# A change to a kernel

A Trainium2 kernel in raw Bass. Each change is traced through the code before it is run; then its result is given, and at the end why.

## The inputs

From the reference program:

~~~python
kernel_name = 'mk_seq_postln_d1_jaxref_r8_1ee1c7'
~~~

The reference program's inputs, by name, type and shape:

~~~text
L0_attn_x: float32 [16, 256, 128]
L0_attn_Wq: float32 [128, 128]
L0_attn_Wk: float32 [128, 128]
L0_attn_Wv: float32 [128, 128]
L0_attn_Wo: float32 [128, 128]
L0_attn_bo: float32 [128]
L0_ffn_ln1_g: float32 [128]
L0_ffn_ln1_b: float32 [128]
L0_ffn_ln2_g: float32 [128]
L0_ffn_ln2_b: float32 [128]
L0_ffn_wq: float32 [128, 128]
L0_ffn_bq: float32 [128]
L0_ffn_wk: float32 [128, 128]
L0_ffn_bk: float32 [128]
L0_ffn_wv: float32 [128, 128]
L0_ffn_bv: float32 [128]
L0_ffn_wo: float32 [128, 128]
L0_ffn_bo: float32 [128]
L0_ffn_gate_w: float32 [128, 8]
L0_ffn_gate_b: float32 [8]
L0_ffn_w1: float32 [8, 128, 512]
L0_ffn_b1: float32 [8, 512]
L0_ffn_w2: float32 [8, 512, 128]
L0_ffn_b2: float32 [8, 128]
~~~

## The kernel

This version passes the check below. Parts that the changes do not touch are left out, as marked.

~~~python
from contextlib import ExitStack
import concourse.bass as bass
from concourse import mybir
F32 = mybir.dt.float32
BF16 = mybir.dt.bfloat16
U32 = mybir.dt.uint32
I32 = mybir.dt.int32
ALU = mybir.AluOpType
ACT = mybir.ActivationFunctionType
AX = mybir.AxisListType
P = 128
B, S, D = 16, 256, 128
H, HD = 16, 8
HH = H // 2
BLK = S // P
JOBS = 2 * B
E, F = 8, 512
FC = F // P
TOK = B * S
# ... lines 20 to 23 left out
UNITS = (6, 8)
LATE_O = (5, 4)
EPS = 1e-5
SCALE = HD ** -0.5
# ... lines 28 to 36 stand in the diff
    return 0 if job < B else 1
def unit_base(job, layer):
    return job * (2 * UNITS[0]) if layer == 0 else job * (2 * UNITS[1]) - B * 2 * (UNITS[1] - UNITS[0])
def run_slots(eng, slot):
# ... lines 41 to 47 left out
    with eng.Fori(10, 14) as i:
        for par in range(2):
# ... lines 50 to 63 stand in the diff
    if not isinstance(value, int):
        eng.sem_inc(HOLDS[eng.engine], 1)
def is_job(k):
    return 0 <= k < JOBS
def seq_postln_kernel(nc, x, Wq, Wk, Wv, Wo, bo, ln1_g, ln1_b, ln2_g, ln2_b, wq, bq, wk, bk, wv, bv,
                      wo, bo1, gate_w, gate_b, w1, b1, w2, b2, out):
    with ExitStack() as ctx:
        def sb(name, shape, dt=F32):
            return ctx.enter_context(nc.sbuf_tensor(name, shape, dt))
        def psum(name, shape):
            return ctx.enter_context(nc.psum_tensor(name, shape, F32))
        def sem(name):
# ... lines 76 to 82 stand in the diff
        causal_b = sb("causal_b", [P, P], BF16)
# ... lines 84 to 90 stand in the diff
        bqk = sb("bqk", [P, 2])
        ln1 = sb("ln1", [P, 2])
        bv_all = sb("bv_all", [P, D])
        bo_all = sb("bo_all", [P, 2, D])
        ln2_all = sb("ln2_all", [P, 2, D])
# ... lines 96 to 102 stand in the diff
        b1_in = sb("b1_in", [E * FC, P])
        xin = sb("xin", [P, 2, BLK, D])
        xres = sb("xres", [P, 2, BLK, D])
        xhat = sb("xhat", [P, BLK, D])
# ... lines 107 to 116 left out
        probs = sb("probs", [P, 2, UNITS[1], 512])
# ... lines 118 to 136 left out
        hnT = sb("hnT", [P, S])
        logits = sb("logits", [P, BLK, E])
        top = sb("top", [P, BLK])
# ... lines 140 to 158 stand in the diff
        tT = sb("tT", [P, 3, D])
        wt = sb("wt", [P, 3, W_COLS])
        midT = sb("midT", [P, 3, F])
        resid = sb("resid", [P, 3, D])
        z = sb("z", [P, 3, D])
# ... lines 164 to 170 stand in the diff
        ps_exp = [psum(f"ps_exp{b}", [P, 512]) for b in range(2)]
        ps_acc = [psum(f"ps_acc{b}", [P, 512]) for b in range(2)]
        ps_mv = psum("ps_mv", [P, 512])
        ps_x = psum("ps_x", [P, 512])
        first_in = sem("first_in")
        consts_in = sem("consts_in")
        experts_in = sem("experts_in")
        biases_in = sem("biases_in")
# ... lines 179 to 184 left out
        rows_out = [sem(f"rows_out{p}") for p in range(2)]
        pads_out = sem("pads_out")
        trow_in = [sem(f"trow_in{p}") for p in range(6)]
        out_out = [sem(f"out_out{p}") for p in range(3)]
        consts_ready = sem("consts_ready")
        zeros_ready = sem("zeros_ready")
        b1_turned = sem("b1_turned")
        biases_ready = sem("biases_ready")
        max_scored = sem("max_scored")
        max_reduced = sem("max_reduced")
        exp_scored = sem("exp_scored")
        exp_done = sem("exp_done")
# ... lines 197 to 201 left out
        m_rows_ready = sem("m_rows_ready")
# ... lines 203 to 210 left out
        v_ready = sem("v_ready")
# ... lines 212 to 240 left out
        rank_step = sem("rank_step")
        base_moved = sem("base_moved")
        slots_ready = sem("slots_ready")
        plan_step = sem("plan_step")
        base_ready = sem("base_ready")
        plan_ready = sem("plan_ready")
        t_turned = sem("t_turned")
        tT_ready = sem("tT_ready")
        wt_ready = sem("wt_ready")
        resid_ready = sem("resid_ready")
        mid_scored = sem("mid_scored")
        midT_ready = sem("midT_ready")
        y_scored = sem("y_scored")
# ... lines 254 to 275 stand in the diff
                k, g, p = n + d, i + (par + d) // 2, (par + d) % 2
# ... lines 277 to 348 left out
            def slot(i, par, n):
# ... lines 350 to 355 left out
                if is_job(n + 2):
# ... lines 357 to 369 stand in the diff
                k, p = n + 1, (par + 1) % 2
                l = layer_of(k)
                r = 2 * p + hf
                done = unit_base(2 * i + par + 1, l) + hf * UNITS[l] + u
                bank = ps_max[u % 2]
                if u == 0:
                    pe.wait_ge(ops_in[r], 16 * LOAD_DMAS * (i + (par + 1) // 2 + 1))
                if not (k == 0 and hf == 0 and u < 2):
                    pe.wait_ge(max_reduced, done - 1)
# ... lines 379 to 389 left out
                else:
# ... lines 391 to 394 left out
                    last = nc.tensor.matmul(bank[:].rearrange("p (a s) -> p a s", a=4), ident_b[:],
                                            causal_b[:].unsqueeze(1).to_broadcast([P, 4, P]), start=False, stop=True,
                                            skip_group_check=True)
                last.then_inc(max_scored, 1)
            def exp_unit(i, par, n, hf, u):
                l = layer_of(n)
                r = 2 * par + hf
                done = unit_base(2 * i + par, l) + hf * UNITS[l] + u
                bank = ps_exp[u % 2]
                if u == 0:
                    pe.wait_ge(m_in[r], 16 * (i + 1))
                if not (n == 0 and hf == 0 and u < 2):
                    pe.wait_ge(exp_done, done - 1)
                if l == 1:
                    a, kb, w0, nw, q0 = u // 4, u // 2 % 2, 2 * (u % 2), 2, 0
                elif u % 3 < 2:
                    a, kb, w0, nw, q0 = u // 3, 0, 2 * (u % 3), 2, 0
# ... lines 412 to 419 left out
                last.then_inc(exp_scored, 1)
# ... lines 421 to 517 left out
            def gate(i, par, n):
# ... lines 519 to 522 left out
                last.then_inc(gated, 1)
            def rank(i, par, n):
# ... lines 525 to 527 left out
                nc.tensor.matmul(ps_x[:, 0:BLK * E], below_b[:], onehot_b[:].rearrange("p b e -> p (b e)"),
                                 start=True, stop=False, skip_group_check=True)
                nc.tensor.matmul(ps_x[:, E:BLK * E], ones_b[:], onehot_b[:, 0], start=False, stop=True, skip_group_check=True)
                for blk in range(BLK):
# ... lines 532 to 537 stand in the diff
                units = max(UNITS[layer_of(k)] for k in (n, n + 1) if is_job(k)) if is_job(n) or is_job(n + 1) else 8
                for u in range(units):
# ... lines 540 to 575 left out
                    if u == 6 and hf == 0 and is_job(n - 2) and layer_of(n - 2) == 1:
# ... lines 577 to 629 stand in the diff
                l = layer_of(n)
                job = 2 * i + par
                done = unit_base(job, l) + hf * UNITS[l] + u
                act.wait_ge(exp_scored, done + 1)
                if u == 0 and n >= 1:
                    act.wait_ge(pv_done, 2 * job - 2 + hf + 1)
                nc.scalar.activation(probs[:, hf, u], ps_exp[u % 2][:], ACT.Exp, scale=SCALE).then_inc(exp_done, 1)
            def load_expert(e):
                act.dma_start(w1_all[:, e * W_COLS:e * W_COLS + F], w1[e]).then_inc(experts_in, 16)
                act.dma_start(w2_sb[:, e * F:(e + 1) * F].rearrange("p (c h) -> p c h", c=FC),
                              w2[e].rearrange("(c p) h -> p c h", p=P)).then_inc(experts_in, 16)
            def copy_max(i, par, n, d, hf):
# ... lines 642 to 645 left out
                nc.scalar.activation(m_rows[:, hf], ps_mv[0:TERMS * HH * BLK, 0:P],
                                     ACT.Copy).then_inc(m_rows_ready, 1)
# ... lines 648 to 674 left out
            def copy_acc(i, par, n, d, hf):
# ... lines 676 to 680 left out
                nc.scalar.activation(oT[:, hf], ps_acc[hf][:, 0:S], ACT.Copy).then_inc(acc_copied, 1)
            def copy_ooT(i, par, n):
# ... lines 683 to 685 left out
                nc.scalar.activation(ooT[:], ps_acc[1][:, 0:S], ACT.Copy).then_inc(ooT_ready, 1)
            def copy_hnT(i, par, n):
                act.wait_ge(hn_turned, 2 * i + par - 1 - B)
# ... lines 689 to 694 stand in the diff
                        exp_unit(i, par, n, hf, u)
# ... lines 696 to 713 left out
                    if u == 5 and hf == 1 and is_job(n + 3):
# ... lines 715 to 759 stand in the diff
                k = n + 1
                l = layer_of(k)
                job = 2 * i + par + 1
                done = unit_base(job, l) + hf * UNITS[l] + u
                dve.wait_ge(max_scored, done + 1)
# ... lines 765 to 874 left out
            def route(i, par, n, step):
# ... lines 876 to 894 left out
                if step < 4:
                    ins.then_inc(route_step, 1)
                else:
                    if n - 3 >= B:
                        dve.wait_ge(rank_step, RANK_STEPS * job)
                    nc.vector.tensor_tensor(onehot_b[:], rev[:].unsqueeze(1).to_broadcast([P, BLK, E]),
                                            first[:].unsqueeze(2).to_broadcast([P, BLK, E]), ALU.is_equal).then_inc(onehot_ready, 1)
# ... lines 902 to 923 stand in the diff
            dve.wait_ge(zeros_ready, 1)
            for a in range(2):
                ins = nc.vector.memset(v_aug[:, :, :, a:H:2, 16 * a + HD:16 * a + HD + 1].rearrange("p j b h c -> p (j b) h c"), 1.0)
            ins.then_inc(zeros_ready, 1)
            def step(i, par, n, hf):
                routed = is_job(n - 2) and layer_of(n - 2) == 1
                for u in range(8):
# ... lines 931 to 947 left out
                    else:
# ... lines 949 to 960 left out
                        if u == 6 and is_job(n + 3):
# ... lines 962 to 967 stand in the diff
                    dve.wait_ge(consts_ready, CONST_STEPS)
                step(i, par, n, 0)
                step(i, par, n, 1)
# ... lines 971 to 1050 stand in the diff
                done = unit_base(2 * i + par, 0) + hf * UNITS[0] + u
                hold(pool, exp_done, done + 1)
# ... lines 1053 to 1108 left out
            def make_rows(i, par, n):
# ... lines 1110 to 1123 left out
                nc.gpsimd.tensor_tensor(yg[:], yn_rows[:], ln2_all[:, 0].unsqueeze(1).to_broadcast([P, BLK, D]),
                                        ALU.mult).then_inc(y_gained, 1)
                hold(pool, y_gained, job + 1)
                nc.gpsimd.tensor_tensor(rows[:, p, :, 0:D], yg[:], ln2_all[:, 1].unsqueeze(1).to_broadcast([P, BLK, D]),
                                        ALU.add).then_inc(rows_ready, 1)
            def scatter_rows(i, par, n):
                p = (par - 3) % 2
# ... lines 1131 to 1138 stand in the diff
                n_const[0] += 1
                hold(pool, consts_ready, n_const[0])
            made(nc.gpsimd.memset(ones_b[:], 1.0))
# ... lines 1142 to 1144 left out
            made(nc.gpsimd.affine_select(out=below_b[:], in_=ones_b[:], compare_op=ALU.is_gt, fill=0.0, base=0,
                                         pattern=[[1, P]], channel_multiplier=-1))
            made(nc.gpsimd.tensor_scalar(causal_b[:], below_b[:], MASKED, None, ALU.mult))
            made(nc.gpsimd.memset(zero_rows[:].bitcast(U32), 0))
# ... lines 1149 to 1160 stand in the diff
            nc.gpsimd.dma_start(b1_in[:], b1.rearrange("e (c f) -> (e c) f", f=P)).then_inc(biases_in, 16)
            nc.gpsimd.dma_start(b2_all[:], b2.partition_broadcast(P)).then_inc(biases_in, 16)
# ... lines 1163 to 1165 left out
            def step(i, par, n, hf):
                for u in range(8):
# ... lines 1168 to 1182 left out
                    if u == 4 and hf == 0 and is_job(n + 3) and layer_of(n + 3) == 1:
# ... lines 1184 to 1189 stand in the diff
                step(i, par, n, 0)
# ... lines 1191 to 1236 stand in the diff
_FEATURE_MAJOR = ('L0_attn_Wq', 'L0_attn_Wk', 'L0_ffn_wq', 'L0_ffn_bq', 'L0_ffn_wk', 'L0_ffn_bk')
# ... lines 1238 to 1259 left out
~~~

## The check

Each version is built for the chip and then run in the instruction-level simulator with its race detector on. The run must end, and the outputs must be finite and agree with the reference within bounds. A version can fail by a data race, a semaphore race, a deadlock, NaN or inf, wrong values, a read of memory that it has not written, or a refusal by the build. The simulator fills memory that was never written with NaN and refuses most reads of bytes that still belong to an earlier tile. The race detector takes semaphore waits and drains, with what follows from them, as order. Queue order serves between TensorE's matmuls and transposes, except in the row-tile case below; on another engine it does not order a compute instruction's write after an earlier compute instruction's read, whatever the distance. It also counts as data races, when nothing orders them, two engines on one PSUM bank and 32-partition quadrant, reads included; two matmuls from different row tiles of one tiling mode into one bank and quadrant; and two Pool instructions in which different Q7 cores both read or both write the same 16 partitions, the cores being counted from each operand's start partition. A wait on an engine's compute instruction covers its earlier compute instructions. Most reads of SBUF or PSUM bytes last written under another tensor's name are refused, padding included.

## Change 1, to the kernel above

~~~diff
--- before.py
+++ after.py
@@ -28,9 +28,11 @@
 MASKED = -3.0e38
 ROW = 2 * D + 4
 TOKEN_AT = 2 * D
-REGION = TOK + P
+JOBS_OF = (11, B - 11)
+REGION = tuple(n * S + P for n in JOBS_OF)
 W_COLS = F + FC + D
-TILES = TOK // P + E - 1
+TILES_OF = tuple(n * S // P + E - 1 for n in JOBS_OF)
+TILES = sum(TILES_OF)
 ONE_ONE = 0x3F803F80
 NOWHERE = 1 << 20
 def layer_of(job):
@@ -50,14 +52,21 @@
             slot(i, par, 20 + par)
     for n in range(28, 34):
         slot(n // 2, n % 2, n)
+TILE_UNITS = {(31, 0): (3, 4, 5, 6, 7), (31, 1): range(8), (32, 0): (0, 2, 3, 4, 5, 6), (32, 1): (0, 1, 2, 4),
+              (33, 0): (4, 5, 6, 7), (33, 1): (0, 1)}
+TILE_STEPS = {at: t - 2 for t, at in enumerate((n, hf, u) for (n, hf), units in TILE_UNITS.items() for u in units)}
+assert len(TILE_STEPS) == TILES_OF[0]
 def run_tiles(eng, first, end, step):
-    for t in range(first, 6):
+    loops = (TILES - 2 - 30) // 6
+    for t in range(first, 30):
         step(0, t)
-    with eng.Fori(0, 5) as i:
-        for t in range(6, 12):
+    with eng.Fori(0, loops) as i:
+        for t in range(30, 36):
             step(i, t)
-    for t in range(36, end):
+    for t in range(30 + 6 * loops, end):
         step(0, t)
+def phase_of(job):
+    return 0 if job < JOBS_OF[0] else 1
 HOLDS = {}
 def hold(eng, sem, value):
     eng.wait_ge(sem, value)
@@ -76,7 +85,7 @@
             return ctx.enter_context(nc.semaphore(name))
         parts_dram = nc.dram_tensor("parts_dram", [2, 2 * TERMS, HD, H, S], BF16).ap()
         x1_dram = nc.dram_tensor("x1_dram", [B, S, D], F32).ap()
-        rows_dram = nc.dram_tensor("rows_dram", [E * REGION + P, ROW], F32).ap()
+        rows_dram = [nc.dram_tensor(f"rows_dram{ph}", [E * REGION[ph] + P, ROW], F32).ap() for ph in range(2)]
         out_rows = out.rearrange("b s d -> (b s) d")
         ident = sb("ident", [P, P])
         ident_b = sb("ident_b", [P, P], BF16)
@@ -84,7 +93,6 @@
         below_b = sb("below_b", [P, P], BF16)
         ones_b = sb("ones_b", [P, P], BF16)
         zero_rows = sb("zero_rows", [TERMS, HH * S], BF16)
-        eps = sb("eps", [P, 1])
         minus_half = sb("minus_half", [P, BLK])
         w_in = sb("w_in", [P, 2, 3, D])
         w_out = sb("w_out", [P, 2, D])
@@ -96,7 +104,7 @@
         gate_w_sb = sb("gate_w_sb", [P, E])
         gate_b_all = sb("gate_b_all", [P, E])
         rev = sb("rev", [P, E])
-        region_at = sb("region_at", [P, E])
+        region_at = sb("region_at", [P, 2, E])
         w1_all = sb("w1_all", [P, E * W_COLS])
         w2_sb = sb("w2_sb", [P, E * FC * D])
         b2_all = sb("b2_all", [P, E, D])
@@ -140,19 +148,19 @@
         is_top = sb("is_top", [P, BLK, E])
         first = sb("first", [P, BLK])
         onehot_b = sb("onehot_b", [P, BLK, E], BF16)
-        base = sb("base", [P, E])
+        base = sb("base", [P, 2, E])
         at = sb("at", [P, BLK, E])
         slot_u = sb("slot_u", [P, 2, BLK], U32)
         pad_rows = sb("pad_rows", [P, ROW])
-        base_i = sb("base_i", [P, E], I32)
+        base_i = sb("base_i", [P, 2, E], I32)
         count_i = sb("count_i", [P, E], I32)
         passed_rows = sb("passed_rows", [P, E])
         ends = sb("ends", [P, 4, E])
-        tile_no = sb("tile_no", [P, TILES, E])
-        past = sb("past", [P, TILES, E])
+        tile_no = sb("tile_no", [P, TILES_OF[0], E])
+        past = sb("past", [P, TILES_OF[0], E])
         tile_e = sb("tile_e", [P, TILES])
         tile_row = sb("tile_row", [P, TILES])
-        row_terms = sb("row_terms", [P, TILES, E])
+        row_terms = sb("row_terms", [P, TILES_OF[0], E])
         tile_e_i = sb("tile_e_i", [P, TILES], I32)
         tile_row_i = sb("tile_row_i", [P, TILES], I32)
         trow = sb("trow", [P, 6, ROW])
@@ -164,7 +172,7 @@
         zst = sb("zst", [P, 3, 6])
         zmv = sb("zmv", [P, 3, 2])
         tokens = sb("tokens", [P, 6, 1], U32)
-        zsd = sb("zsd", [P, 3])
+        zve = sb("zve", [P, 3])
         zrstd = sb("zrstd", [P, 3])
         zout = sb("zout", [P, 3, D])
         ps_max = [psum(f"ps_max{b}", [P, 512]) for b in range(2)]
@@ -254,22 +262,23 @@
         z_ready = sem("z_ready")
         z_stats = sem("z_stats")
         z_moments = sem("z_moments")
-        z_sd = sem("z_sd")
+        z_var = sem("z_var")
         z_rstd = sem("z_rstd")
         z_out = sem("z_out")
         for e in (nc.vector, nc.gpsimd, nc.sync):
             HOLDS[e.engine] = sem(f"holds{len(HOLDS) % 3}")
         ROUTE_STEPS = 3
+        PLAN_STEPS = 10
         RANK_STEPS = 2
         N_CONSTS = 6 + 2 + 2 + 3 + 2 + 2
         CONST_STEPS = 19
         IDENT_STEPS = 3
         block = ctx.enter_context(nc.Block())
-        def pad_regions(eng, experts):
-            eng.wait_ge(base_ready, 1)
+        def pad_regions(eng, ph, experts):
+            eng.wait_ge(base_ready, ph + 1)
             for e in experts:
-                at_row = eng.value_load(base_i[0:1, e:e + 1], min_val=0, max_val=E * REGION)
-                eng.dma_start(rows_dram[bass.ds(at_row, P)], pad_rows[:]).then_inc(pads_out, 16)
+                at_row = eng.value_load(base_i[0:1, ph, e:e + 1], min_val=0, max_val=E * REGION[ph])
+                eng.dma_start(rows_dram[ph][bass.ds(at_row, P)], pad_rows[:]).then_inc(pads_out, 16)
         @block.sync
         def _(sp):
             def load_input(i, par, n, d):
@@ -357,13 +366,41 @@
                     store_parts(i, par, n, 2)
                 if is_job(n):
                     load_max(i, par, n, 0, 1)
+                if n == JOBS - 2:
+                    pad_regions(sp, 0, range(0, E, 2))
+                    pad_behind(0)
                 if is_job(n + 2):
                     load_ops(i, par, n, 2, 0)
                 if is_job(n + 1):
                     load_max(i, par, n, 1, 0)
                 if is_job(n - 1) and layer_of(n - 1) == 0:
                     store_x1(i, par, n)
+                if n == JOBS - 2:
+                    rows_complete(0)
+                    for t in range(3):
+                        load_t(0, t)
+            def load_t(i, t):
+                ph = 0 if t < TILES_OF[0] else 1
+                at_row = sp.value_load(tile_row_i[0:1, bass.ds(6 * i + t, 1)], min_val=0, max_val=E * REGION[ph])
+                if t >= 6:
+                    hold(sp, t_turned, 6 * i + t - 5)
+                    hold(sp, resid_ready, 6 * i + t - 5)
+                sp.dma_start(trow[:, t % 6], rows_dram[ph][bass.ds(at_row, P)]).then_inc(trow_in[t % 6], 16)
+            def rows_complete(ph):
+                sp.wait_ge(plan_ready, ph + 1)
+                for p in range(2):
+                    jobs = (sum(JOBS_OF[:ph + 1]) + 1 - p) // 2
+                    sp.wait_ge(rows_out[p], 32 * jobs)
+                sp.wait_ge(pads_out, 16 * (E + 1) * (ph + 1))
+            def pad_behind(ph):
+                sp.dma_start(rows_dram[ph][E * REGION[ph]:E * REGION[ph] + P], pad_rows[:]).then_inc(pads_out, 16)
             run_slots(sp, slot)
+            for t in range(3, TILES_OF[0]):
+                load_t(0, t)
+            pad_regions(sp, 1, range(0, E, 2))
+            pad_behind(1)
+            rows_complete(1)
+            run_tiles(sp, TILES_OF[0], TILES, load_t)
         @block.tensor
         def _(pe):
             def max_unit(i, par, n, hf, u):
@@ -532,6 +569,46 @@
                     last = nc.tensor.matmul(ps_x[:, BLK * E:(BLK + 1) * E], ones_b[:], onehot_b[:, blk],
                                             start=(blk == 0), stop=(blk == BLK - 1), skip_group_check=True)
                 last.then_inc(ranked, 1)
+            def turn_t(i, t):
+                pe.wait_ge(trow_in[t % 6], 16 * (i + t // 6 + 1))
+                if t >= 2:
+                    pe.wait_ge(tT_ready, 6 * i + t - 1)
+                nc.tensor.transpose(ps_mv[:, (2 + t % 2) * P:(3 + t % 2) * P], trow[:, t % 6, 0:D], ident[:]).then_inc(t_turned, 1)
+            def mid_t(i, t):
+                bank = ps_max[t % 2]
+                pe.wait_ge(tT_ready, 6 * i + t + 1)
+                pe.wait_ge(wt_ready, 6 * i + t + 1)
+                if t >= 2:
+                    pe.wait_ge(midT_ready, 6 * i + t - 1)
+                for c in range(FC):
+                    last = nc.tensor.matmul(bank[:, c * P:(c + 1) * P], wt[:, t % 3, c * P:(c + 1) * P], tT[:, t % 3],
+                                            start=True, stop=True, skip_group_check=True)
+                last.then_inc(mid_scored, 1)
+            def y_t(i, t, number):
+                to = ps_mv[:, (t % 2) * P:(t % 2 + 1) * P]
+                e = pe.value_load(tile_e_i[0:1, bass.ds(number, 1)], min_val=0, max_val=E - 1)
+                pe.wait_ge(midT_ready, 6 * i + t + 1)
+                if t >= 2:
+                    pe.wait_ge(z_ready, 6 * i + t - 1)
+                for c in range(FC):
+                    last = nc.tensor.matmul(to, midT[:, t % 3, c * P:(c + 1) * P],
+                                            w2_sb[:, bass.ds(e * F + c * D, D)], start=(c == 0), stop=(c == FC - 1),
+                                            skip_group_check=True)
+                last.then_inc(y_scored, 1)
+            def expert_step(i, t):
+                if t == -2:
+                    pe.wait_ge(experts_in, 16 * 2 * E)
+                    pe.wait_ge(max_reduced, unit_base(JOBS, 1))
+                    pe.wait_ge(m_rows_ready, 2 * JOBS)
+                    pe.wait_ge(v_ready, JOBS)
+                if t in (0, TILES_OF[0]):
+                    pe.wait_ge(plan_ready, 1 + t // TILES_OF[0])
+                if t + 2 < TILES:
+                    turn_t(i, t + 2)
+                if 0 <= t + 1 < TILES:
+                    mid_t(i, t + 1)
+                if 0 <= t:
+                    y_t(i, t, 6 * i + t)
             pe.wait_ge(consts_ready, IDENT_STEPS)
             pe.wait_ge(first_in, 32)
             def step(i, par, n, hf):
@@ -577,53 +654,20 @@
                         gate(i, par, n)
                     if u == 7 and hf == 1 and is_job(n - 2) and layer_of(n - 2) == 1:
                         rank(i, par, n)
+                    if (n, hf, u) in TILE_STEPS:
+                        expert_step(0, TILE_STEPS[n, hf, u])
             def slot(i, par, n):
                 if n == -1:
                     pe.wait_ge(consts_in, 16 * N_CONSTS)
                     pe.wait_ge(consts_ready, CONST_STEPS)
+                    pe.wait_ge(biases_in, 16 * 2)
+                    nc.tensor.transpose(ps_acc[0][:, 0:E * FC], b1_in[:], ident[0:E * FC, 0:E * FC]).then_inc(b1_turned, 1)
+                if n == 0:
+                    pe.wait_ge(biases_ready, 1)
                 step(i, par, n, 0)
                 step(i, par, n, 1)
             run_slots(pe, slot)
-            pe.wait_ge(biases_in, 16 * 2)
-            pe.wait_ge(slots_ready, B)
-            nc.tensor.transpose(ps_x[:, 0:E * FC], b1_in[:], ident[0:E * FC, 0:E * FC]).then_inc(b1_turned, 1)
-            pe.wait_ge(biases_ready, 1)
-            pe.wait_ge(plan_ready, 1)
-            pe.wait_ge(experts_in, 16 * 2 * E)
-            def turn_t(i, t):
-                pe.wait_ge(trow_in[t % 6], 16 * (i + t // 6 + 1))
-                if t >= 2:
-                    pe.wait_ge(tT_ready, 6 * i + t - 1)
-                nc.tensor.transpose((ps_x, ps_exp[1])[t % 2][:, 0:P], trow[:, t % 6, 0:D], ident[:]).then_inc(t_turned, 1)
-            def mid_t(i, t):
-                bank = (ps_max[0], ps_max[1], ps_exp[0])[t % 3]
-                pe.wait_ge(tT_ready, 6 * i + t + 1)
-                pe.wait_ge(wt_ready, 6 * i + t + 1)
-                if t >= 3:
-                    pe.wait_ge(midT_ready, 6 * i + t - 2)
-                for c in range(FC):
-                    last = nc.tensor.matmul(bank[:, c * P:(c + 1) * P], wt[:, t % 3, c * P:(c + 1) * P], tT[:, t % 3],
-                                            start=True, stop=True, skip_group_check=True)
-                last.then_inc(mid_scored, 1)
-            def y_t(i, t, number):
-                bank = (ps_mv, ps_acc[0], ps_acc[1])[t % 3]
-                e = pe.value_load(tile_e_i[0:1, bass.ds(number, 1)], min_val=0, max_val=E - 1)
-                pe.wait_ge(midT_ready, 6 * i + t + 1)
-                if t >= 3:
-                    pe.wait_ge(z_ready, 6 * i + t - 2)
-                for c in range(FC):
-                    last = nc.tensor.matmul(bank[:, 0:D], midT[:, t % 3, c * P:(c + 1) * P],
-                                            w2_sb[:, bass.ds(e * F + c * D, D)], start=(c == 0), stop=(c == FC - 1),
-                                            skip_group_check=True)
-                last.then_inc(y_scored, 1)
-            def expert_step(i, t):
-                if t + 2 < TILES:
-                    turn_t(i, t + 2)
-                if 0 <= t + 1 < TILES:
-                    mid_t(i, t + 1)
-                if 0 <= t:
-                    y_t(i, t, 6 * i + t)
-            run_tiles(pe, -2, TILES, expert_step)
+            run_tiles(pe, TILES_OF[0] - 2, TILES, expert_step)
         @block.scalar
         def _(act):
             def exp_unit(i, par, n, hf, u):
@@ -689,6 +733,25 @@
                 if n - 3 >= B:
                     act.wait_ge(gated, 2 * i + par - 2 - B)
                 nc.scalar.activation(hnT[:], ps_x[:, 0:S], ACT.Copy).then_inc(hnT_ready, 1)
+            def relu_mid(i, t):
+                bank = ps_max[t % 2]
+                act.wait_ge(mid_scored, 6 * i + t + 1)
+                if t >= 3:
+                    act.wait_ge(y_scored, 6 * i + t - 2)
+                for c in range(FC):
+                    ins = nc.scalar.activation(midT[:, t % 3, c * P:(c + 1) * P], bank[:, c * P:(c + 1) * P], ACT.Relu,
+                                               bias=wt[:, t % 3, F + c:F + c + 1])
+                ins.then_inc(midT_ready, 1)
+            def copy_tT(i, t):
+                act.wait_ge(t_turned, 6 * i + t + 1)
+                if t >= 3:
+                    act.wait_ge(mid_scored, 6 * i + t - 2)
+                nc.scalar.activation(tT[:, t % 3], ps_mv[:, (2 + t % 2) * P:(3 + t % 2) * P], ACT.Copy).then_inc(tT_ready, 1)
+            def expert_step(i, t):
+                if 0 <= t < TILES:
+                    relu_mid(i, t)
+                if t + 2 < TILES:
+                    copy_tT(i, t + 2)
             def step(i, par, n, hf):
                 for u in range(8):
                     if is_job(n) and u < UNITS[layer_of(n)]:
@@ -715,45 +778,24 @@
                         first_qk(i, par, n)
                     if u == 6 and hf == 1 and is_job(n + 3):
                         second_qk(i, par, n)
+                    if (n, hf, u) == (JOBS - 2, 0, 6):
+                        pad_regions(act, 0, range(1, E, 2))
+                    if (n, hf, u) in TILE_STEPS:
+                        expert_step(0, TILE_STEPS[n, hf, u])
             def slot(i, par, n):
+                if n == -1:
+                    by_expert = w1_all[:].rearrange("p (e w) -> p e w", e=E)
+                    act.wait_ge(b1_turned, 1)
+                    nc.scalar.activation(by_expert[:, :, F:F + FC], ps_acc[0][:, 0:E * FC].rearrange("p (e c) -> p e c", e=E),
+                                         ACT.Copy)
+                    nc.scalar.activation(by_expert[:, :, F + FC:W_COLS], b2_all[:], ACT.Copy).then_inc(biases_ready, 1)
                 if n == 0:
                     act.wait_ge(consts_in, 16 * N_CONSTS)
                 step(i, par, n, 0)
                 step(i, par, n, 1)
             run_slots(act, slot)
-            pad_regions(act, range(1, E, 2))
-            by_expert = w1_all[:].rearrange("p (e w) -> p e w", e=E)
-            act.wait_ge(b1_turned, 1)
-            nc.scalar.activation(by_expert[:, :, F:F + FC], ps_x[:, 0:E * FC].rearrange("p (e c) -> p e c", e=E), ACT.Copy)
-            nc.scalar.activation(by_expert[:, :, F + FC:W_COLS], b2_all[:], ACT.Copy).then_inc(biases_ready, 1)
-            def relu_mid(i, t):
-                bank = (ps_max[0], ps_max[1], ps_exp[0])[t % 3]
-                act.wait_ge(mid_scored, 6 * i + t + 1)
-                if t >= 3:
-                    act.wait_ge(y_scored, 6 * i + t - 2)
-                for c in range(FC):
-                    ins = nc.scalar.activation(midT[:, t % 3, c * P:(c + 1) * P], bank[:, c * P:(c + 1) * P], ACT.Relu,
-                                               bias=wt[:, t % 3, F + c:F + c + 1])
-                ins.then_inc(midT_ready, 1)
-            def copy_tT(i, t):
-                act.wait_ge(t_turned, 6 * i + t + 1)
-                if t >= 3:
-                    act.wait_ge(mid_scored, 6 * i + t - 2)
-                nc.scalar.activation(tT[:, t % 3], (ps_x, ps_exp[1])[t % 2][:, 0:P], ACT.Copy).then_inc(tT_ready, 1)
-            def deviation_t(i, t):
-                r = t % 3
-                act.wait_ge(z_moments, 6 * i + t + 1)
-                if t >= 3:
-                    act.wait_ge(z_rstd, 6 * i + t - 2)
-                nc.scalar.activation(zsd[:, r:r + 1], zmv[:, r, 1:2], ACT.Sqrt, bias=eps[:]).then_inc(z_sd, 1)
-            def expert_step(i, t):
-                if 0 <= t < TILES:
-                    relu_mid(i, t)
-                if t + 2 < TILES:
-                    copy_tT(i, t + 2)
-                if 0 <= t - 1:
-                    deviation_t(i, t - 1)
-            run_tiles(act, -2, TILES + 1, expert_step)
+            pad_regions(act, 1, range(1, E, 2))
+            run_tiles(act, TILES_OF[0] - 2, TILES, expert_step)
         @block.vector
         def _(dve):
             def reduce_unit(i, par, n, hf, u):
@@ -902,22 +944,129 @@
             def place(i, par, n, step):
                 job = 2 * i + par - 3 - B
                 p = (par - 3) % 2
+                ph = phase_of(n - 3 - B)
                 if step == 0:
                     dve.wait_ge(ranked, job + 1)
                     if n - 4 >= B:
                         dve.wait_ge(base_moved, job)
                     nc.vector.tensor_tensor(at[:], ps_x[:, 0:BLK * E].rearrange("p (b e) -> p b e", b=BLK),
-                                            base[:].unsqueeze(1).to_broadcast([P, BLK, E]), ALU.add).then_inc(rank_step, 1)
+                                            base[:, ph].unsqueeze(1).to_broadcast([P, BLK, E]), ALU.add).then_inc(rank_step, 1)
                 if step == 1:
                     dve.wait_ge(rank_step, RANK_STEPS * job + 1)
                     nc.vector.tensor_tensor(at[:], at[:], onehot_b[:], ALU.mult).then_inc(rank_step, 1)
-                    nc.vector.tensor_tensor(base[:], base[:], ps_x[:, BLK * E:(BLK + 1) * E], ALU.add).then_inc(base_moved, 1)
+                    nc.vector.tensor_tensor(base[:, ph], base[:, ph], ps_x[:, BLK * E:(BLK + 1) * E], ALU.add).then_inc(base_moved, 1)
                 if step == 2:
                     dve.wait_ge(rank_step, RANK_STEPS * job + 2)
                     if n - 5 >= B:
                         dve.wait_ge(rows_out[p], 32 * (i + (par - 3) // 2 - B // 2))
                     with nc.allow_low_precision(reason="whole numbers, one of them not zero"):
                         nc.vector.tensor_reduce(slot_u[:, p], at[:], AX.X, ALU.add).then_inc(slots_ready, 1)
+            def plan(ph, step):
+                n_tiles = TILES_OF[ph]
+                of = slice(ph * TILES_OF[0], ph * TILES_OF[0] + n_tiles)
+                per_tile = [P, n_tiles, E]
+                done = ph * PLAN_STEPS + step
+                if step == 0:
+                    dve.wait_ge(base_moved, sum(JOBS_OF[:ph + 1]))
+                    if ph == 1:
+                        dve.wait_ge(plan_ready, 1)
+                    nc.vector.tensor_copy(base_i[:, ph], base[:, ph]).then_inc(base_ready, 1)
+                    ins = nc.vector.scalar_tensor_tensor(out=count_i[:], in0=base[:, ph], scalar=float(P - 1),
+                                                         in1=region_at[:, ph], op0=ALU.add, op1=ALU.subtract)
+                else:
+                    dve.wait_ge(plan_step, done)
+                if step == 1:
+                    ins = nc.vector.tensor_scalar(count_i[:], count_i[:], 7, None, ALU.arith_shift_right)
+                if step == 2:
+                    ins = nc.vector.tensor_copy(ends[:, 0], count_i[:])
+                if step == 3:
+                    nc.vector.tensor_scalar(passed_rows[:], ends[:, 0], -float(P), float(REGION[ph]), ALU.mult, ALU.add)
+                if step in (3, 4, 5):
+                    t, by = step - 3, 1 << (step - 3)
+                    nc.vector.tensor_copy(ends[:, t + 1, 0:by], ends[:, t, 0:by])
+                    ins = nc.vector.tensor_tensor(ends[:, t + 1, by:E], ends[:, t, by:E], ends[:, t, 0:E - by], ALU.add)
+                if step == 6:
+                    ins = nc.vector.tensor_tensor(past[:, 0:n_tiles], tile_no[:, 0:n_tiles],
+                                                  ends[:, 3].unsqueeze(1).to_broadcast(per_tile), ALU.is_ge)
+                if step == 7:
+                    nc.vector.tensor_reduce(tile_e[:, of], past[:, 0:n_tiles], AX.X, ALU.add)
+                    ins = nc.vector.tensor_tensor(row_terms[:, 0:n_tiles], past[:, 0:n_tiles],
+                                                  passed_rows[:].unsqueeze(1).to_broadcast(per_tile), ALU.mult)
+                if step == 8:
+                    nc.vector.tensor_scalar(tile_e_i[:, of], tile_e[:, of], float(E - 1), None, ALU.min)
+                    ins = nc.vector.tensor_reduce(tile_row[:, of], row_terms[:, 0:n_tiles], AX.X, ALU.add)
+                if step == 9:
+                    ins = nc.vector.scalar_tensor_tensor(out=tile_row[:, of], in0=tile_no[:, 0:n_tiles, 0], scalar=float(P),
+                                                         in1=tile_row[:, of], op0=ALU.mult, op1=ALU.add)
+                if step < PLAN_STEPS:
+                    ins.then_inc(plan_step, 1)
+                else:
+                    nc.vector.tensor_scalar(tile_row_i[:, of], tile_row[:, of], float(E * REGION[ph]), None,
+                                            ALU.min).then_inc(plan_ready, 1)
+            def pick_expert(i, t, number):
+                if t in (0, TILES_OF[0]):
+                    dve.wait_ge(plan_ready, 1 + t // TILES_OF[0])
+                e = dve.value_load(tile_e_i[0:1, bass.ds(number, 1)], min_val=0, max_val=E - 1)
+                if t >= 3:
+                    dve.wait_ge(midT_ready, 6 * i + t - 2)
+                    dve.wait_ge(resid_ready, 6 * i + t - 2)
+                nc.vector.tensor_copy(wt[:, t % 3], w1_all[:, bass.ds(e * W_COLS, W_COLS)]).then_inc(wt_ready, 1)
+            def residual_t(i, t):
+                dve.wait_ge(trow_in[t % 6], 16 * (i + t // 6 + 1))
+                dve.wait_ge(wt_ready, 6 * i + t + 1)
+                if t >= 3:
+                    dve.wait_ge(z_ready, 6 * i + t - 2)
+                nc.vector.tensor_tensor(resid[:, t % 3], trow[:, t % 6, D:2 * D], wt[:, t % 3, F + FC:W_COLS], ALU.add)
+                if t >= 6:
+                    dve.wait_ge(out_out[t % 3], 16 * (2 * i + t // 3 - 1))
+                nc.vector.tensor_copy(tokens[:, t % 6],
+                                      trow[:, t % 6, TOKEN_AT:TOKEN_AT + 1].bitcast(U32)).then_inc(resid_ready, 1)
+            def add_t(i, t):
+                dve.wait_ge(y_scored, 6 * i + t + 1)
+                dve.wait_ge(resid_ready, 6 * i + t + 1)
+                if t >= 3:
+                    dve.wait_ge(z_out, 6 * i + t - 2)
+                nc.vector.tensor_tensor(z[:, t % 3], ps_mv[:, (t % 2) * P:(t % 2 + 1) * P], resid[:, t % 3],
+                                        ALU.add).then_inc(z_ready, 1)
+            def statistics_t(i, t):
+                dve.wait_ge(z_ready, 6 * i + t + 1)
+                if t >= 3:
+                    dve.wait_ge(z_moments, 6 * i + t - 2)
+                nc.vector.bn_stats(zst[:, t % 3], z[:, t % 3]).then_inc(z_stats, 1)
+            def mean_var_t(i, t):
+                hold(dve, z_stats, 6 * i + t + 1)
+                nc.vector.bn_aggr(zmv[:, t % 3], zst[:, t % 3]).then_inc(z_moments, 1)
+            def add_eps_t(i, t):
+                r = t % 3
+                dve.wait_ge(z_moments, 6 * i + t + 1)
+                if t >= 3:
+                    dve.wait_ge(z_rstd, 6 * i + t - 2)
+                nc.vector.tensor_scalar(zve[:, r:r + 1], zmv[:, r, 1:2], EPS, None, ALU.add).then_inc(z_var, 1)
+            def out_t(i, t):
+                r = t % 3
+                dve.wait_ge(z_rstd, 6 * i + t + 1)
+                if t >= 3:
+                    dve.wait_ge(out_out[r], 16 * (2 * i + t // 3))
+                nc.vector.tensor_scalar(zout[:, r], z[:, r], zmv[:, r, 0:1], zrstd[:, r:r + 1],
+                                        ALU.subtract, ALU.mult).then_inc(z_out, 1)
+            def expert_step(i, t):
+                if t == -2:
+                    dve.wait_ge(biases_ready, 1)
+                    dve.wait_ge(experts_in, 16 * 2 * E)
+                if 0 <= t - 1 < TILES:
+                    add_t(i, t - 1)
+                if -1 <= t and t + 1 < TILES:
+                    residual_t(i, t + 1)
+                if 0 <= t - 1 < TILES:
+                    statistics_t(i, t - 1)
+                if 0 <= t - 2:
+                    out_t(i, t - 2)
+                if 0 <= t - 1 < TILES:
+                    mean_var_t(i, t - 1)
+                if t + 2 < TILES:
+                    pick_expert(i, t + 2, 6 * i + t + 2)
+                if 0 <= t - 1 < TILES:
+                    add_eps_t(i, t - 1)
             for r in range(4):
                 nc.vector.memset(q_ops[:, r].rearrange("p h s -> p (h s)").bitcast(U32), 0)
             nc.vector.memset(v_aug[:], 0.0).then_inc(zeros_ready, 1)
@@ -962,6 +1111,10 @@
                             rest_qk(i, par, n)
                         if u < 4 and routed:
                             route(i, par, n, u + 1)
+                    if n == B + JOBS_OF[0] + 2 and 3 <= 8 * hf + u <= 3 + PLAN_STEPS:
+                        plan(0, 8 * hf + u - 3)
+                    if (n, hf, u) in TILE_STEPS:
+                        expert_step(0, TILE_STEPS[n, hf, u])
             def slot(i, par, n):
                 if n == 0:
                     dve.wait_ge(consts_in, 16 * N_CONSTS)
@@ -971,80 +1124,9 @@
             run_slots(dve, slot)
             for t in range(3):
                 place((JOBS + 2) // 2, 0, JOBS + 2, t)
-            plan = [0]
-            def chained(ins):
-                ins.then_inc(plan_step, 1)
-                plan[0] += 1
-                dve.wait_ge(plan_step, plan[0])
-            dve.wait_ge(slots_ready, B)
-            per_tile = [P, TILES, E]
-            nc.vector.tensor_copy(base_i[:], base[:]).then_inc(base_ready, 1)
-            chained(nc.vector.scalar_tensor_tensor(out=count_i[:], in0=base[:], scalar=float(P - 1), in1=region_at[:],
-                                                   op0=ALU.add, op1=ALU.subtract))
-            chained(nc.vector.tensor_scalar(count_i[:], count_i[:], 7, None, ALU.arith_shift_right))
-            chained(nc.vector.tensor_copy(ends[:, 0], count_i[:]))
-            nc.vector.tensor_scalar(passed_rows[:], ends[:, 0], -float(P), float(REGION), ALU.mult, ALU.add)
-            for t, by in enumerate((1, 2, 4)):
-                nc.vector.tensor_copy(ends[:, t + 1, 0:by], ends[:, t, 0:by])
-                chained(nc.vector.tensor_tensor(ends[:, t + 1, by:E], ends[:, t, by:E], ends[:, t, 0:E - by], ALU.add))
-            chained(nc.vector.tensor_tensor(past[:], tile_no[:], ends[:, 3].unsqueeze(1).to_broadcast(per_tile), ALU.is_ge))
-            nc.vector.tensor_reduce(tile_e[:], past[:], AX.X, ALU.add)
-            chained(nc.vector.tensor_tensor(row_terms[:], past[:], passed_rows[:].unsqueeze(1).to_broadcast(per_tile), ALU.mult))
-            nc.vector.tensor_scalar(tile_e_i[:], tile_e[:], float(E - 1), None, ALU.min)
-            chained(nc.vector.tensor_reduce(tile_row[:], row_terms[:], AX.X, ALU.add))
-            chained(nc.vector.scalar_tensor_tensor(out=tile_row[:], in0=tile_no[:, :, 0], scalar=float(P), in1=tile_row[:],
-                                                   op0=ALU.mult, op1=ALU.add))
-            nc.vector.tensor_scalar(tile_row_i[:], tile_row[:], float(E * REGION), None, ALU.min).then_inc(plan_ready, 1)
-            def pick_expert(i, t, number):
-                e = dve.value_load(tile_e_i[0:1, bass.ds(number, 1)], min_val=0, max_val=E - 1)
-                if t >= 3:
-                    dve.wait_ge(midT_ready, 6 * i + t - 2)
-                    dve.wait_ge(resid_ready, 6 * i + t - 2)
-                nc.vector.tensor_copy(wt[:, t % 3], w1_all[:, bass.ds(e * W_COLS, W_COLS)]).then_inc(wt_ready, 1)
-            def add_t(i, t):
-                dve.wait_ge(y_scored, 6 * i + t + 1)
-                dve.wait_ge(resid_ready, 6 * i + t + 1)
-                if t >= 3:
-                    dve.wait_ge(z_out, 6 * i + t - 2)
-                nc.vector.tensor_tensor(z[:, t % 3], (ps_mv, ps_acc[0], ps_acc[1])[t % 3][:, 0:D], resid[:, t % 3],
-                                        ALU.add).then_inc(z_ready, 1)
-            def statistics_t(i, t):
-                dve.wait_ge(z_ready, 6 * i + t + 1)
-                if t >= 3:
-                    dve.wait_ge(z_moments, 6 * i + t - 2)
-                nc.vector.bn_stats(zst[:, t % 3], z[:, t % 3]).then_inc(z_stats, 1)
-            def mean_var_t(i, t):
-                hold(dve, z_stats, 6 * i + t + 1)
-                nc.vector.bn_aggr(zmv[:, t % 3], zst[:, t % 3]).then_inc(z_moments, 1)
-            def invert_t(i, t):
-                r = t % 3
-                dve.wait_ge(z_sd, 6 * i + t + 1)
-                if t >= 3:
-                    dve.wait_ge(z_out, 6 * i + t - 2)
-                nc.vector.reciprocal(zrstd[:, r:r + 1], zsd[:, r:r + 1]).then_inc(z_rstd, 1)
-            def out_t(i, t):
-                r = t % 3
-                dve.wait_ge(z_rstd, 6 * i + t + 1)
-                if t >= 3:
-                    dve.wait_ge(out_out[r], 16 * (2 * i + t // 3))
-                nc.vector.tensor_scalar(zout[:, r], z[:, r], zmv[:, r, 0:1], zrstd[:, r:r + 1],
-                                        ALU.subtract, ALU.mult).then_inc(z_out, 1)
-            dve.wait_ge(biases_ready, 1)
-            dve.wait_ge(experts_in, 16 * 2 * E)
-            def expert_step(i, t):
-                if 0 <= t - 1 < TILES:
-                    add_t(i, t - 1)
-                if 0 <= t - 2:
-                    invert_t(i, t - 2)
-                if 0 <= t - 1 < TILES:
-                    statistics_t(i, t - 1)
-                if 0 <= t - 2:
-                    out_t(i, t - 2)
-                if 0 <= t - 1 < TILES:
-                    mean_var_t(i, t - 1)
-                if t + 2 < TILES:
-                    pick_expert(i, t + 2, 6 * i + t + 2)
-            run_tiles(dve, -2, TILES + 2, expert_step)
+            for t in range(PLAN_STEPS + 1):
+                plan(1, t)
+            run_tiles(dve, TILES_OF[0] - 2, TILES + 2, expert_step)
         @block.gpsimd
         def _(pool):
             def mask_unit(i, par, n, hf, u):
@@ -1131,8 +1213,23 @@
                 hold(pool, slots_ready, 2 * i + par - 2 - B)
                 for blk in range(BLK):
                     nc.gpsimd.indirect_dma_start(
-                        out=rows_dram, out_offset=bass.IndirectOffsetOnAxis(ap=slot_u[:, p, blk:blk + 1], axis=0),
+                        out=rows_dram[phase_of(n - 3 - B)], out_offset=bass.IndirectOffsetOnAxis(ap=slot_u[:, p, blk:blk + 1], axis=0),
                         in_=rows[:, p, blk, :], in_offset=None).then_inc(rows_out[p], 16)
+            def deviation_t(i, t):
+                r = t % 3
+                hold(pool, z_var, 6 * i + t + 1)
+                nc.gpsimd.tensor_tensor(zrstd[:, r:r + 1], zve[:, r:r + 1], minus_half[:, 0:1], ALU.pow).then_inc(z_rstd, 1)
+            def scatter_t(i, t):
+                r = t % 3
+                hold(pool, z_out, 6 * i + t + 1)
+                nc.gpsimd.indirect_dma_start(
+                    out=out_rows, out_offset=bass.IndirectOffsetOnAxis(ap=tokens[:, t % 6], axis=0),
+                    in_=zout[:, r], in_offset=None, bounds_check=TOK - 1, oob_is_err=False).then_inc(out_out[r], 16)
+            def expert_step(i, t):
+                if 0 <= t - 2:
+                    scatter_t(i, t - 2)
+                if 0 <= t - 1 < TILES:
+                    deviation_t(i, t - 1)
             n_const = [0]
             def made(ins):
                 ins.then_inc(consts_ready, 1)
@@ -1149,12 +1246,13 @@
             for r in range(4):
                 made(nc.gpsimd.memset(k_ops[:, r].rearrange("p h s -> p (h s)").bitcast(U32), ONE_ONE))
             made(nc.gpsimd.memset(minus_half[:], -0.5))
-            made(nc.gpsimd.memset(eps[:], EPS))
             made(nc.gpsimd.iota(rev[:], [[-1, E]], base=E, channel_multiplier=0, allow_small_or_imprecise_dtypes=True))
-            made(nc.gpsimd.iota(region_at[:], [[REGION, E]], base=0, channel_multiplier=0, allow_small_or_imprecise_dtypes=True))
+            for ph in range(2):
+                made(nc.gpsimd.iota(region_at[:, ph], [[REGION[ph], E]], base=0, channel_multiplier=0,
+                                    allow_small_or_imprecise_dtypes=True))
             made(nc.gpsimd.tensor_copy(base[:], region_at[:]))
             made(nc.gpsimd.iota(token_no[:], [[P, BLK]], base=0, channel_multiplier=1, allow_small_or_imprecise_dtypes=True))
-            made(nc.gpsimd.iota(tile_no[:], [[1, TILES], [0, E]], base=0, channel_multiplier=0, allow_small_or_imprecise_dtypes=True))
+            made(nc.gpsimd.iota(tile_no[:], [[1, TILES_OF[0]], [0, E]], base=0, channel_multiplier=0, allow_small_or_imprecise_dtypes=True))
             made(nc.gpsimd.memset(pad_rows[:], 0.0))
             made(nc.gpsimd.iota(pad_rows[:, TOKEN_AT:TOKEN_AT + 1].bitcast(I32), [[0, 1]], base=NOWHERE, channel_multiplier=0))
             assert n_const[0] == CONST_STEPS
@@ -1184,6 +1282,8 @@
                         normalise_input(i, par, n)
                     if u == 3 and hf == 0 and is_job(n - 3) and layer_of(n - 3) == 1:
                         scatter_rows(i, par, n)
+                    if (n, hf, u) in TILE_STEPS:
+                        expert_step(0, TILE_STEPS[n, hf, u])
             def slot(i, par, n):
                 if n == 0:
                     hold(pool, consts_in, 16 * N_CONSTS)
@@ -1191,46 +1291,9 @@
                 step(i, par, n, 1)
             run_slots(pool, slot)
             scatter_rows((JOBS + 2) // 2, 0, JOBS + 2)
-            def add_b2(i, t):
-                hold(pool, wt_ready, 6 * i + t + 1)
-                hold(pool, trow_in[t % 6], 16 * (i + t // 6 + 1))
-                if t >= 3:
-                    hold(pool, z_ready, 6 * i + t - 2)
-                if t >= 6:
-                    hold(pool, out_out[t % 3], 16 * (2 * i + t // 3 - 1))
-                nc.gpsimd.tensor_copy(tokens[:, t % 6], trow[:, t % 6, TOKEN_AT:TOKEN_AT + 1].bitcast(U32))
-                nc.gpsimd.tensor_tensor(resid[:, t % 3], trow[:, t % 6, D:2 * D], wt[:, t % 3, F + FC:W_COLS],
-                                        ALU.add).then_inc(resid_ready, 1)
-            def scatter_t(i, t):
-                r = t % 3
-                hold(pool, resid_ready, 6 * i + t + 1)
-                hold(pool, z_out, 6 * i + t + 1)
-                nc.gpsimd.indirect_dma_start(
-                    out=out_rows, out_offset=bass.IndirectOffsetOnAxis(ap=tokens[:, t % 6], axis=0),
-                    in_=zout[:, r], in_offset=None, bounds_check=TOK - 1, oob_is_err=False).then_inc(out_out[r], 16)
-            def expert_step(i, t):
-                if t + 1 < TILES:
-                    add_b2(i, t + 1)
-                if 0 <= t - 2:
-                    scatter_t(i, t - 2)
-            run_tiles(pool, -1, TILES + 2, expert_step)
+            run_tiles(pool, TILES_OF[0] - 2, TILES + 2, expert_step)
             for r in range(3):
-                hold(pool, out_out[r], 16 * TILES // 3)
-        @block.sync
-        def _(sp):
-            pad_regions(sp, range(0, E, 2))
-            sp.dma_start(rows_dram[E * REGION:E * REGION + P], pad_rows[:]).then_inc(pads_out, 16)
-            sp.wait_ge(plan_ready, 1)
-            for p in range(2):
-                sp.wait_ge(rows_out[p], 16 * B)
-            sp.wait_ge(pads_out, 16 * (E + 1))
-            def load_t(i, t):
-                at_row = sp.value_load(tile_row_i[0:1, bass.ds(6 * i + t, 1)], min_val=0, max_val=E * REGION)
-                if t >= 6:
-                    hold(sp, t_turned, 6 * i + t - 5)
-                    hold(sp, resid_ready, 6 * i + t - 5)
-                sp.dma_start(trow[:, t % 6], rows_dram[bass.ds(at_row, P)]).then_inc(trow_in[t % 6], 16)
-            run_tiles(sp, 0, TILES, load_t)
+                hold(pool, out_out[r], 16 * ((TILES + 2 - r) // 3))
 _INS = ['L0_attn_x', 'L0_attn_Wq', 'L0_attn_Wk', 'L0_attn_Wv', 'L0_attn_Wo', 'L0_attn_bo', 'L0_ffn_ln1_g', 'L0_ffn_ln1_b',
         'L0_ffn_ln2_g', 'L0_ffn_ln2_b', 'L0_ffn_wq', 'L0_ffn_bq', 'L0_ffn_wk', 'L0_ffn_bk', 'L0_ffn_wv', 'L0_ffn_bv',
         'L0_ffn_wo', 'L0_ffn_bo', 'L0_ffn_gate_w', 'L0_ffn_gate_b', 'L0_ffn_w1', 'L0_ffn_b1', 'L0_ffn_w2', 'L0_ffn_b2']
~~~

### Trace

**1. Diff, hunk by hunk.**
- Constants: `JOBS_OF` = (11, 5), `REGION` = (2944, 1408), `TILES_OF` = (29, 17), `TILES` = 46.
- `TILE_UNITS`/`TILE_STEPS` place tile steps in slots 31 to 33; `run_tiles` now breaks at 30; `phase_of` is new.
- `rows_dram` becomes two DRAM tensors; `eps` goes; `region_at`, `base`, `base_i` gain a phase index; `zsd` becomes `zve`, `z_sd` becomes `z_var`.
- `pad_regions` takes a phase. SP gets pads, `rows_complete` and `load_t` inside and after the slots.
- PE: `turn_t` moves to `ps_mv` columns 256:512, `y_t` to `ps_mv` columns 0:256, `mid_t` to `ps_max[t % 2]`. The b1 transpose moves to slot -1 in `ps_acc[0]`.
- ACT: `relu_mid` and `copy_tT` move; the Sqrt step goes; the bias packing moves to slot -1.
- DVE: stepwise `plan(ph, step)`, with `residual_t` and `add_eps_t` new. Pool: `deviation_t` by `ALU.pow`; `add_b2` goes.

**2. Counts.** `TILE_UNITS` holds 5+8+6+4+4+2 = 29 entries, so steps -2 to 26 run in the slots and `run_tiles` starts at 27. `loops` = (46-2-30)//6 = 2: unrolled 27..29, loop tiles 30..41, then from 42. The moduli 2, 3 and 6 survive the `6 * i` offset. In the loop's last trip t+2 = 43 < 46, so the static guards are right. The constants lose `eps` and gain one `region_at` iota, so 19 still holds. The final `out_out` waits are 16, 15 and 15 scatters, 46 in all.

**3. Can phase 0 be complete when SP loads tiles at n = 30?** Layer-1 jobs are slots 16..31; the eleventh is 26, placed at n = 29. `plan(0, ...)` runs at `n == B + JOBS_OF[0] + 2` = 29, positions 3 to 13, with base_moved >= 11. `rows_complete(0)` waits for rows_out 192 and 160. Could job 12's increments meet the 192? At n = 31, `place` waits for rows_out[0] >= 32*(15-1-8) = 192 before it writes the `slot_u` that job 12's scatter needs. That closes it.

**4. Can phase-1 pads meet the pads_out >= 144 wait?** ACT issues them after its slots, in which `copy_tT` waits for t_turned. PE's transpose waits for trow_in, and SP starts those loads only after its 144 wait. SP's own phase-1 pads come later in its queue. No ambiguity here.

**5. Does PE at (31,0,6) block SP?** Step 1 turns tile 3, which SP loads only after `run_slots`. The printed part of SP slot 31 asks for the job-31 maximum load. PE's t = -2 step already waited for m_rows_ready at 2*JOBS, so that load has its source. Slots 32 and 33 have no job to load in the printed lines. Part of SP's slot is left out; the printed part shows no cycle.

**6. Statistics buffers.** `deviation_t(t)` rewrites `zrstd[r]`, which `out_t(t-3)` read. Pool waits for z_var t+1; its producer `add_eps_t(t)` is in step t+1, after `out_t(t-3)` of step t-1, and a wait covers earlier DVE work. `bn_aggr(t)` over `zmv[r]` follows `hold(dve, z_stats, ...)`, which covers that `out_t` as well. `tokens` of tile 6 waits for out_out[0] >= 16, tile 0's scatter. `zve` waits for z_rstd. Each is ordered.

**7. The moved bias work.** In slot -1 PE waits for biases_in 32 and consts_ready, then transposes into `ps_acc[0]`; ACT waits for b1_turned. PE waits for biases_ready at n == 0. ACT writes columns F.. of each expert while the expert loads write columns 0..F, so the bytes are disjoint.

**8. What does `ps_mv` now hold?** `ps_mv = psum("ps_mv", [P, 512])` in fp32 is 512 * 4 = 2048 bytes per partition, one bank. The Trainium skill's PSUM page says that any two engines among TensorE, ScalarE and VectorE on one bank and 32-partition quadrant collide, even at disjoint columns, reads included. All accesses here cover all 128 partitions. PE writes `ps_mv[:, (2 + t % 2) * P:...]` and `ps_mv[:, (t % 2) * P:...]`, ACT reads the former and DVE the latter. Previously the two transpose parities used `ps_x` and `ps_exp[1]`, and y used `ps_mv`, `ps_acc[0]` and `ps_acc[1]`, all separate banks.

**9. First trips.** At t = -2 PE runs `turn_t(0)` into columns 256:384, increment t_turned to 1. ACT waits for 1 and runs `copy_tT(0)`. At t = -1 PE runs `turn_t(1)`; its `if t >= 2` wait is skipped. It writes columns 384:512 while `copy_tT(0)` may be reading the bank. Does something between order them? The exp unit at u = 4 asks exp_done for units 0..2 only, while ACT's copy follows unit 3. Some attention lines are left out, so a second case without them is needed.

**10. Middle trip, outside the slots.** Take step t = 30 of `run_tiles`, i = 0.
- PE: `turn_t(32)` after tT_ready >= 31; `mid_t(31)` after tT_ready >= 32; `y_t(30)` after midT_ready >= 31.
- ACT: `relu_mid(30)` brings midT_ready to 31; then `copy_tT(32)` waits for t_turned >= 33 and mid_scored >= 30.

`y_t(30)` writes `ps_mv` columns 0:128 as soon as `relu_mid(30)` is done. `copy_tT(32)` reads `ps_mv` columns 256:384 right after the same `relu_mid(30)`. Does PE wait for `copy_tT(32)` before `y_t(30)`? That needs tT_ready 33; the largest value PE has waited for is 32. Does ACT wait for `y_t(30)`? y_scored enters `relu_mid` as 6i+t-2 only, here 28. Neither direction is ordered.

**11. DVE side.** `add_t(30)` waits for y_scored >= 31 and reads columns 0:128. PE next issues `turn_t(33)`, waiting for tT_ready >= 32 and for no z_ready, so it writes the same bank under that read. `y_t(31)` waits only for z_ready 30, which covers tile 29. ACT's `copy_tT(33)` against `add_t(30)` also has no wait between them. The column double buffering protects bytes but not the bank.

**12. The rest.** `mid_t` on `ps_max[t % 2]` waits for midT_ready t-1, so a bank is not rewritten under its `relu_mid`. At t = -2, max_reduced covers earlier readers of these banks. The `pow` on Pool uses SBUF operands only. The SBUF arrays by tile shrink from 39 to 29 tiles, so space is no concern.

**13. Weighing.** No printed line leads to a build refusal or a certain deadlock. The `ps_mv` sharing leaves TensorE, ScalarE and VectorE unordered on one bank from the first tiles, and in every steady step regardless of timing. The forecast is that the race detector reports a PSUM bank conflict on `ps_mv`, first probably `turn_t(1)` against `copy_tT(0)`.

Verdict before the run: it fails with a data race (chance of passing: 6 in 100).

### Result

The version failed with a data race.

~~~text
PsumBankConflict: PSUM bank conflict (core 0): Activation READ(ps_mv) and the earlier PE WRITE(ps_mv) both use PSUM bank 6, partitions 0-31, and nothing orders them: the earlier instruction is PE instruction #3823 and engine Activation is only synchronized with PE instructions through #3818.
Prior Instruction I-5449 :  PE Matmult wait:S[trow_in1]>=16 out=[dt.float32@ps_mv_set+384:[[512, 128], [1, 128]]] in=[dt.float32@ident_set:[[128, 128], [1, 128]], dt.float32@trow_set+260:[[1560, 128], [1, 128]]] start_tensor_calc=True stop_tensor_calc=True is_transpose=True tile_size=(128, 128) tile_position=(0, 0)  update:S[t_turned]++1
Current Instruction I-8940 : ACT Activation wait:S[t_turned]>=1 out=[dt.float32@tT_set:[[384, 128], [1, 128]]] in=[dt.float32@ps_mv_set+256:[[512, 128], [1, 128]], 0, 1, 0] func=ActivationFunctionType.Copy  update:S[tT_ready]++1
~~~

## Trying a fix

Step 9 found this pair, and steps 10 and 11 the steady form. PE's write at `ps_mv_set+384`, reading `trow_set+260`, is `turn_t(1)`, instruction #3823; ACT's read at `+256` is `copy_tT(0)`, synchronized through #3818 only. Both use bank 6.

~~~diff
--- before.py
+++ after.py
@@ -572,13 +572,15 @@
             def turn_t(i, t):
                 pe.wait_ge(trow_in[t % 6], 16 * (i + t // 6 + 1))
-                if t >= 2:
-                    pe.wait_ge(tT_ready, 6 * i + t - 1)
-                nc.tensor.transpose(ps_mv[:, (2 + t % 2) * P:(3 + t % 2) * P], trow[:, t % 6, 0:D], ident[:]).then_inc(t_turned, 1)
-            def mid_t(i, t):
-                bank = ps_max[t % 2]
-                pe.wait_ge(tT_ready, 6 * i + t + 1)
-                pe.wait_ge(wt_ready, 6 * i + t + 1)
+                if t >= 1:
+                    pe.wait_ge(tT_ready, 6 * i + t)
                 if t >= 2:
                     pe.wait_ge(midT_ready, 6 * i + t - 1)
+                nc.tensor.transpose(ps_max[0][:, 0:P], trow[:, t % 6, 0:D], ident[:]).then_inc(t_turned, 1)
+            def mid_t(i, t):
+                bank = ps_max[0]
+                pe.wait_ge(tT_ready, 6 * i + t + (2 if t + 1 < TILES else 1))
+                pe.wait_ge(wt_ready, 6 * i + t + 1)
+                if t >= 1:
+                    pe.wait_ge(midT_ready, 6 * i + t)
                 for c in range(FC):
                     last = nc.tensor.matmul(bank[:, c * P:(c + 1) * P], wt[:, t % 3, c * P:(c + 1) * P], tT[:, t % 3],
@@ -586,5 +588,5 @@
                 last.then_inc(mid_scored, 1)
             def y_t(i, t, number):
-                to = ps_mv[:, (t % 2) * P:(t % 2 + 1) * P]
+                to = (ps_max[1], ps_mv)[t % 2][:, 0:D]
                 e = pe.value_load(tile_e_i[0:1, bass.ds(number, 1)], min_val=0, max_val=E - 1)
                 pe.wait_ge(midT_ready, 6 * i + t + 1)
@@ -735,5 +737,5 @@
                 nc.scalar.activation(hnT[:], ps_x[:, 0:S], ACT.Copy).then_inc(hnT_ready, 1)
             def relu_mid(i, t):
-                bank = ps_max[t % 2]
+                bank = ps_max[0]
                 act.wait_ge(mid_scored, 6 * i + t + 1)
                 if t >= 3:
@@ -747,5 +749,5 @@
                 if t >= 3:
                     act.wait_ge(mid_scored, 6 * i + t - 2)
-                nc.scalar.activation(tT[:, t % 3], ps_mv[:, (2 + t % 2) * P:(3 + t % 2) * P], ACT.Copy).then_inc(tT_ready, 1)
+                nc.scalar.activation(tT[:, t % 3], ps_max[0][:, 0:P], ACT.Copy).then_inc(tT_ready, 1)
             def expert_step(i, t):
                 if 0 <= t < TILES:
@@ -1027,5 +1029,5 @@
                 if t >= 3:
                     dve.wait_ge(z_out, 6 * i + t - 2)
-                nc.vector.tensor_tensor(z[:, t % 3], ps_mv[:, (t % 2) * P:(t % 2 + 1) * P], resid[:, t % 3],
+                nc.vector.tensor_tensor(z[:, t % 3], (ps_max[1], ps_mv)[t % 2][:, 0:D], resid[:, t % 3],
                                         ALU.add).then_inc(z_ready, 1)
             def statistics_t(i, t):
~~~

`ps_max[0]` now serves only `turn_t` and `mid_t`, with each PE write after the last ACT read. `ps_max[1]` and `ps_mv` alternate for `y_t`, and z_ready covers the `add_t` of two tiles before. The new waits ask only for ACT work of the same or an earlier step, so no cycle shows; the last tile asks for one copy fewer. A second fault behind the first, in the pads, the plan or left-out users of these banks, remains the main risk. Chance of passing: 77 in 100.

The patched version passed the check.

The run confirms the five hunks as one set: the patched version passes, though it was not run on a chip, and no hunk is proven alone. The patch cures the fault and gives up an overlap: `mid_t` no longer writes one bank while `relu_mid` reads another. The forecast's "now serves only `turn_t` and `mid_t`" is false: `max_unit` also uses `ps_max[0]`, through `bank = ps_max[u % 2]`, before the tile steps. No other place to mend shows.

## Why change 1 failed

The Trainium skill's PSUM page gives the rule: two engines on one PSUM bank and 32-partition quadrant need an order, even at disjoint columns. Before the change, `ps_x` and `ps_exp[1]` kept the two transpose parities in separate banks.

A chip would be harmed whenever the accesses overlap: the skill page reports `PSUM_COLLISION`, status 1004 and wrong reads.

The trace in hindsight. The forecast was right, down to the first pair. Step 12 has one false statement: "the SBUF arrays by tile shrink from 39 to 29 tiles". Only `tile_no`, `past` and `row_terms` do; `tile_e`, `tile_row`, `tile_e_i` and `tile_row_i` grow from 39 to 46. Step 5 on SP, and step 9 on the attention lines, rested partly on left-out code; the message settles step 9's doubt. Steps 10 and 11 named further conflicts around y that this run did not show. The patched version lacks them, since y alternates between two banks that hold no transposes, and PE waits there for `z_ready` at t - 1, which covers the last read of the same bank.

To carry over. When a change packs double buffers from separate PSUM banks into columns of one bank, check that any two accesses by different engines to the bank in one 32-partition quadrant are ordered, reads included, and not only those to the same columns.
